# Pair-interaction products split into two column halves of the PE array, with the PSUM gram buffer, its evacuation, the store and the table staging resized to match

A Trainium2 kernel in raw Bass, reviewed for correctness before it was run.

## The reference

~~~python
import numpy as np
import jax
import jax.numpy as jnp
def _softmax(x, axis=-1):
    return jax.nn.softmax(x, axis=axis)
def _gelu(x):
    return jax.nn.gelu(x, approximate=True)
def _silu(x):
    return jax.nn.silu(x)
def _sigmoid(x):
    return jax.nn.sigmoid(x)
def _layernorm(x, axis=-1, eps=1e-05):
    m = jnp.mean(x, axis=axis, keepdims=True)
    v = jnp.var(x, axis=axis, keepdims=True)
    return (x - m) / jnp.sqrt(v + eps)
def _scatter_add(tgt, idx, src, axis=0):
    return tgt.at[idx].add(src)
def _segment_sum(src, seg, n):
    return jax.ops.segment_sum(src, seg, n)
kernel_name = 'mk_dlrm_tower_d1_rec_r8_9b7a50'
def setup_inputs(seed: int=0):
    np.random.seed(seed)
    _w = jnp.asarray
    def _rec_inputs():
        import jax
        import jax.numpy as jnp
        _tk = jax.random.key(seed)
        ids = jnp.stack([jax.random.randint(jax.random.fold_in(_tk, 200 + f), (2048,), 0, v, jnp.int32) for f, v in enumerate([1250, 1250, 125000, 1250, 1000, 1250, 12500, 1000, 1250, 1000, 1250, 1000, 1000, 1250, 1250, 1000, 1250, 12500, 12500, 12500, 1000, 1250, 12500, 1250, 1000, 12500, 12500])], axis=1)
        tbl_0 = 0.05 * jax.random.normal(jax.random.fold_in(_tk, 500 + 0), (1250, 128), jnp.float32)
        tbl_1 = 0.05 * jax.random.normal(jax.random.fold_in(_tk, 500 + 1), (1250, 128), jnp.float32)
        tbl_2 = 0.05 * jax.random.normal(jax.random.fold_in(_tk, 500 + 2), (125000, 128), jnp.float32)
        tbl_3 = 0.05 * jax.random.normal(jax.random.fold_in(_tk, 500 + 3), (1250, 128), jnp.float32)
        tbl_4 = 0.05 * jax.random.normal(jax.random.fold_in(_tk, 500 + 4), (1000, 128), jnp.float32)
        tbl_5 = 0.05 * jax.random.normal(jax.random.fold_in(_tk, 500 + 5), (1250, 128), jnp.float32)
        tbl_6 = 0.05 * jax.random.normal(jax.random.fold_in(_tk, 500 + 6), (12500, 128), jnp.float32)
        tbl_7 = 0.05 * jax.random.normal(jax.random.fold_in(_tk, 500 + 7), (1000, 128), jnp.float32)
        tbl_8 = 0.05 * jax.random.normal(jax.random.fold_in(_tk, 500 + 8), (1250, 128), jnp.float32)
        tbl_9 = 0.05 * jax.random.normal(jax.random.fold_in(_tk, 500 + 9), (1000, 128), jnp.float32)
        tbl_10 = 0.05 * jax.random.normal(jax.random.fold_in(_tk, 500 + 10), (1250, 128), jnp.float32)
        tbl_11 = 0.05 * jax.random.normal(jax.random.fold_in(_tk, 500 + 11), (1000, 128), jnp.float32)
        tbl_12 = 0.05 * jax.random.normal(jax.random.fold_in(_tk, 500 + 12), (1000, 128), jnp.float32)
        tbl_13 = 0.05 * jax.random.normal(jax.random.fold_in(_tk, 500 + 13), (1250, 128), jnp.float32)
        tbl_14 = 0.05 * jax.random.normal(jax.random.fold_in(_tk, 500 + 14), (1250, 128), jnp.float32)
        tbl_15 = 0.05 * jax.random.normal(jax.random.fold_in(_tk, 500 + 15), (1000, 128), jnp.float32)
        tbl_16 = 0.05 * jax.random.normal(jax.random.fold_in(_tk, 500 + 16), (1250, 128), jnp.float32)
        tbl_17 = 0.05 * jax.random.normal(jax.random.fold_in(_tk, 500 + 17), (12500, 128), jnp.float32)
        tbl_18 = 0.05 * jax.random.normal(jax.random.fold_in(_tk, 500 + 18), (12500, 128), jnp.float32)
        tbl_19 = 0.05 * jax.random.normal(jax.random.fold_in(_tk, 500 + 19), (12500, 128), jnp.float32)
        tbl_20 = 0.05 * jax.random.normal(jax.random.fold_in(_tk, 500 + 20), (1000, 128), jnp.float32)
        tbl_21 = 0.05 * jax.random.normal(jax.random.fold_in(_tk, 500 + 21), (1250, 128), jnp.float32)
        tbl_22 = 0.05 * jax.random.normal(jax.random.fold_in(_tk, 500 + 22), (12500, 128), jnp.float32)
        tbl_23 = 0.05 * jax.random.normal(jax.random.fold_in(_tk, 500 + 23), (1250, 128), jnp.float32)
        tbl_24 = 0.05 * jax.random.normal(jax.random.fold_in(_tk, 500 + 24), (1000, 128), jnp.float32)
        tbl_25 = 0.05 * jax.random.normal(jax.random.fold_in(_tk, 500 + 25), (12500, 128), jnp.float32)
        tbl_26 = 0.05 * jax.random.normal(jax.random.fold_in(_tk, 500 + 26), (12500, 128), jnp.float32)
        _rk = jax.random.fold_in(_tk, 7)
        r_bottom_mlp_out = 4.13588e-05 + 0.999923 * jax.random.normal(jax.random.fold_in(_rk, 101), (2048, 128), jnp.float32)
        W_top1 = 0.0405887 * jax.random.normal(jax.random.fold_in(_tk, 801), (607, 512), jnp.float32)
        W_top2 = 0.0441942 * jax.random.normal(jax.random.fold_in(_tk, 802), (512, 256), jnp.float32)
        W_top3 = 0.0625 * jax.random.normal(jax.random.fold_in(_tk, 803), (256, 1), jnp.float32)
        b_top1 = jnp.zeros((512,), jnp.float32)
        b_top2 = jnp.zeros((256,), jnp.float32)
        return (r_bottom_mlp_out, ids, tbl_0, tbl_1, tbl_2, tbl_3, tbl_4, tbl_5, tbl_6, tbl_7, tbl_8, tbl_9, tbl_10, tbl_11, tbl_12, tbl_13, tbl_14, tbl_15, tbl_16, tbl_17, tbl_18, tbl_19, tbl_20, tbl_21, tbl_22, tbl_23, tbl_24, tbl_25, tbl_26, W_top1, b_top1, W_top2, b_top2, W_top3)
    r_bottom_mlp_out, ids, tbl_0, tbl_1, tbl_2, tbl_3, tbl_4, tbl_5, tbl_6, tbl_7, tbl_8, tbl_9, tbl_10, tbl_11, tbl_12, tbl_13, tbl_14, tbl_15, tbl_16, tbl_17, tbl_18, tbl_19, tbl_20, tbl_21, tbl_22, tbl_23, tbl_24, tbl_25, tbl_26, W_top1, b_top1, W_top2, b_top2, W_top3 = _rec_inputs()
    def _L0_rec_setup():
        import jax, jax.numpy as jnp
        import numpy as np
        NUM_FEATURES = 27
        def _tril_indices(F):
            idx = []
            for i in range(F):
                for j in range(i):
                    idx.append(i * F + j)
            return np.asarray(idx, dtype=np.int32)
        TRIL_IDX = _tril_indices(NUM_FEATURES)
        key = jax.random.key(seed)
        k1, k2 = jax.random.split(key)
        B, F, D = (8192, NUM_FEATURES, 128)
        features = jax.random.normal(k1, (B, F, D), dtype=jnp.float32)
        bottom_mlp_out = jax.random.normal(k2, (B, D), dtype=jnp.float32)
        return {'features': features, 'bottom_mlp_out': bottom_mlp_out}
    _L0_rec_all = _L0_rec_setup()
    _L0_rec_in = {k: v for k, v in _L0_rec_all.items() if k in ()}
    del _L0_rec_all
    return {'r_bottom_mlp_out': r_bottom_mlp_out, 'ids': ids, 'tbl_0': tbl_0, 'tbl_1': tbl_1, 'tbl_2': tbl_2, 'tbl_3': tbl_3, 'tbl_4': tbl_4, 'tbl_5': tbl_5, 'tbl_6': tbl_6, 'tbl_7': tbl_7, 'tbl_8': tbl_8, 'tbl_9': tbl_9, 'tbl_10': tbl_10, 'tbl_11': tbl_11, 'tbl_12': tbl_12, 'tbl_13': tbl_13, 'tbl_14': tbl_14, 'tbl_15': tbl_15, 'tbl_16': tbl_16, 'tbl_17': tbl_17, 'tbl_18': tbl_18, 'tbl_19': tbl_19, 'tbl_20': tbl_20, 'tbl_21': tbl_21, 'tbl_22': tbl_22, 'tbl_23': tbl_23, 'tbl_24': tbl_24, 'tbl_25': tbl_25, 'tbl_26': tbl_26, 'W_top1': W_top1, 'b_top1': b_top1, 'W_top2': W_top2, 'b_top2': b_top2, 'W_top3': W_top3}
def reference(r_bottom_mlp_out, ids, tbl_0, tbl_1, tbl_2, tbl_3, tbl_4, tbl_5, tbl_6, tbl_7, tbl_8, tbl_9, tbl_10, tbl_11, tbl_12, tbl_13, tbl_14, tbl_15, tbl_16, tbl_17, tbl_18, tbl_19, tbl_20, tbl_21, tbl_22, tbl_23, tbl_24, tbl_25, tbl_26, W_top1, b_top1, W_top2, b_top2, W_top3):
    import jax
    import jax.numpy as jnp
    def _L0_rec_ref(features, bottom_mlp_out):
        import jax, jax.numpy as jnp
        import numpy as np
        NUM_FEATURES = 27
        def _tril_indices(F):
            idx = []
            for i in range(F):
                for j in range(i):
                    idx.append(i * F + j)
            return np.asarray(idx, dtype=np.int32)
        TRIL_IDX = _tril_indices(NUM_FEATURES)
        B = features.shape[0]
        F = features.shape[1]
        interactions = jnp.einsum('bfd,bgd->bfg', features, features)
        interactions = interactions.reshape(B, F * F)
        x = interactions[:, TRIL_IDX]
        return jnp.concatenate([bottom_mlp_out, x], axis=1)
    e = jnp.stack([tbl_0[ids[:, 0]], tbl_1[ids[:, 1]], tbl_2[ids[:, 2]], tbl_3[ids[:, 3]], tbl_4[ids[:, 4]], tbl_5[ids[:, 5]], tbl_6[ids[:, 6]], tbl_7[ids[:, 7]], tbl_8[ids[:, 8]], tbl_9[ids[:, 9]], tbl_10[ids[:, 10]], tbl_11[ids[:, 11]], tbl_12[ids[:, 12]], tbl_13[ids[:, 13]], tbl_14[ids[:, 14]], tbl_15[ids[:, 15]], tbl_16[ids[:, 16]], tbl_17[ids[:, 17]], tbl_18[ids[:, 18]], tbl_19[ids[:, 19]], tbl_20[ids[:, 20]], tbl_21[ids[:, 21]], tbl_22[ids[:, 22]], tbl_23[ids[:, 23]], tbl_24[ids[:, 24]], tbl_25[ids[:, 25]], tbl_26[ids[:, 26]]], axis=1)
    z = _L0_rec_ref(e, r_bottom_mlp_out)
    z = z.reshape(z.shape[0], -1)
    h = jnp.concatenate([z, r_bottom_mlp_out], axis=1)
    h = jnp.maximum(h @ W_top1 + b_top1, 0.0)
    h = jnp.maximum(h @ W_top2 + b_top2, 0.0)
    y = h @ W_top3
    return y
_drawn_inputs = setup_inputs
def setup_inputs(seed=0):
    import zlib
    import numpy as np
    out = dict(_drawn_inputs(seed))
    spreads = {'b_top1': (0.0, 0.1), 'b_top2': (0.0, 0.1)}
    factors = {'tbl_0': 4.819,
     'tbl_1': 5.021,
     'tbl_2': 4.639,
     'tbl_3': 4.193,
     'tbl_4': 4.854,
     'tbl_5': 4.245,
     'tbl_6': 4.813,
     'tbl_7': 4.144,
     'tbl_8': 4.621,
     'tbl_9': 4.993,
     'tbl_10': 4.418,
     'tbl_11': 4.547,
     'tbl_12': 4.575,
     'tbl_13': 4.317,
     'tbl_14': 4.791,
     'tbl_15': 4.975,
     'tbl_16': 4.67,
     'tbl_17': 4.959,
     'tbl_18': 4.199,
     'tbl_19': 4.349,
     'tbl_20': 4.445,
     'tbl_21': 4.916,
     'tbl_22': 4.785,
     'tbl_23': 4.954,
     'tbl_24': 4.453,
     'tbl_25': 5.05,
     'tbl_26': 4.662}
    for name, (base, spread) in spreads.items():
        noise = np.random.default_rng([zlib.crc32(name.encode()), seed]).standard_normal(out[name].shape)
        drawn = base * np.exp(spread * noise) if base else spread * noise
        out[name] = jnp.asarray(drawn.astype(out[name].dtype))
    for name, factor in factors.items():
        out[name] = (out[name] * factor).astype(out[name].dtype)
    return out
~~~

## The kernel before

This version passed the check below.

~~~python
from contextlib import ExitStack
import concourse.bass as bass
from concourse import mybir
F32 = mybir.dt.float32
F32R = mybir.dt.float32r
I32 = mybir.dt.int32
U32 = mybir.dt.uint32
ALU = mybir.AluOpType
ACT = mybir.ActivationFunctionType
P = 128
QUADS = 4
QS = P // QUADS
HALF = 2 * P
BANK = 512
BANKS = 4
SELECTED = 10
SPAN = 8
RING = 3
TILE_SLOTS = 2
STAGE = 3
def table_chunks(rows):
    chunks = -(-rows // P)
    while rows % chunks:
        chunks += 1
    return rows // chunks, chunks
def dlrm_tower(nc, bottom, ids, sel_ids, gather_tables, select_tables, w_top1, b_top1, w_top2, b_top2, w_top3, out):
    B, D = bottom.shape
    NGA, NSEL = len(gather_tables), len(select_tables)
    NF = NGA + NSEL
    HALVES = B // HALF
    TILES = 2 * HALVES
    PAIRS = NF * (NF - 1) // 2
    H1, H2 = w_top1.shape[1], w_top2.shape[1]
    M1, M2 = H1 // P, H2 // P
    QN = HALF // QUADS
    assert D == P and w_top1.shape[0] == D + PAIRS + D and NF < QS and M1 == 4 and M2 == 2
    NG = NF - 1
    PAIR_ROWS = [min(P, PAIRS - a) for a in range(0, PAIRS, P)]
    CH = len(PAIR_ROWS)
    X_ORDER = [CH] + list(reversed(range(CH)))
    X_ROWS = PAIR_ROWS + [D]
    PACKS = []
    for f in range(1, NF):
        k, g = f * (f - 1) // 2, 0
        while g < f:
            n = min(f - g, P - k % P)
            PACKS.append((f, g, n, k // P, k % P))
            k, g = k + n, g + n
    PACKS.sort(key=lambda pack: -pack[3])
    PACKS_OF = [len([pack for pack in PACKS if pack[3] == c]) for c in range(CH)]
    POOL_PACKS_OF = [len([pack for pack in PACKS[2::3] if pack[3] == c]) for c in range(CH)]
    assert CH == 3
    NGR = -(-NGA // 4)
    GROUPS = [list(range(g * NGA // NGR, (g + 1) * NGA // NGR)) for g in range(NGR)]
    shapes = sorted({t.shape[0] for t in select_tables})
    FOURS = []
    for rows in shapes:
        of_shape = [i for i in range(NSEL) if select_tables[i].shape[0] == rows]
        FOURS += [(of_shape[a:a + 4],) + table_chunks(rows) for a in range(0, len(of_shape), 4)]
    K = FOURS[0][1]
    assert all(k == K for _, k, _ in FOURS) and all(four[-1] - four[0] == len(four) - 1 for four, _, _ in FOURS)
    CHUNKS = [table_chunks(t.shape[0])[1] for t in select_tables]
    CHUNK_AT = [sum(CHUNKS[:i]) for i in range(NSEL)]
    TABLE_ORDER = [i for four, _, _ in FOURS for i in four]
    ONEHOTS = [(j, c) for j, (_, _, chunks) in enumerate(FOURS) for c in range(chunks)]
    ROW_IDS = sorted({c for _, _, c in FOURS})
    ROW_AT = {c: sum(x for x in ROW_IDS if x < c) for c in ROW_IDS}
    NOH = len(ONEHOTS)
    GRAMS = P // QUADS // SPAN
    ROWS = QUADS * NF
    COLS = QUADS * NG
    use, fill, used, upto = {}, {}, [0] * BANKS, {}
    def take(*key):
        n = use["next"] = use.get("next", -1) + 1
        use[key] = (n % BANKS, used[n % BANKS])
        used[n % BANKS] += 1
        if key[0] != "select":
            fill[key] = len(fill) + 1
        upto[key] = list(used)
    def take_mlp(h, *layers):
        for layer in layers:
            for m in range({"mlp1": 2, "mlp2": M2, "mlp3": 1}[layer]):
                take(layer, h, m)
    for h in range(HALVES):
        for j, (four, _, _) in enumerate(FOURS):
            for b in range(-(-len(four) // 2)):
                take("select", h, j, b)
        for g in range(NGR):
            take("rows", 2 * h, g)
        if h:
            take_mlp(h - 1, "mlp1")
        take("bottom", h)
        for g in range(NGR):
            take("rows", 2 * h + 1, g)
        if h:
            take_mlp(h - 1, "mlp2", "mlp3")
    take_mlp(HALVES - 1, "mlp1", "mlp2", "mlp3")
    ids_v = ids.rearrange("(n p) f -> p n f", p=P)
    bottom_v = bottom.rearrange("(m b p) d -> m p b d", b=HALF // P, p=P)
    out_v = out.rearrange("(m s t b) one -> m t s (b one)", s=QUADS, t=2, b=QS)
    grams = nc.dram_tensor("grams", [TILES, QUADS, NF, NG, QS], F32, kind="Internal").ap()
    with ExitStack() as ctx:
        def sb(name, shape, dt=F32):
            return ctx.enter_context(nc.sbuf_tensor(name, shape, dt))
        def sem(name):
            return ctx.enter_context(nc.semaphore(name))
        ident = sb("ident", [P, P])
        row_id = sb("row_id", [P, sum(ROW_IDS)], I32)
        row_idf = sb("row_idf", [P, sum(ROW_IDS)])
        ids_all = sb("ids_all", [P, TILES, NGA], I32)
        ids_bc = sb("ids_bc", [P, NSEL, HALF], I32)
        onehot = sb("onehot", [P, RING, 4 * HALF], F32R)
        tab_hi = sb("tab_hi", [P, sum(CHUNKS), D], F32R)
        tab_lo = sb("tab_lo", [P, sum(CHUNKS), D], F32R)
        emb = sb("emb", [P, TILE_SLOTS, NGA, D])
        embT = sb("embT", [P, 2, P, NF])
        inter = sb("inter", [P, COLS, QS])
        packed = sb("packed", [P, CH, HALF])
        bot = sb("bot", [P, HALF // P, D])
        x_hi = sb("x_hi", [P, CH + 1, HALF], F32R)
        x_lo = sb("x_lo", [P, CH + 1, HALF], F32R)
        w1_hi = sb("w1_hi", [P, CH + 1, H1], F32R)
        w1_lo = sb("w1_lo", [P, CH + 1, H1], F32R)
        w2 = sb("w2", [P, M1, H2])
        w3 = sb("w3", [P, M2])
        b1 = sb("b1", [P, M1])
        b2 = sb("b2", [P, M2])
        h1 = sb("h1", [P, M1, HALF])
        h2 = sb("h2", [P, M2, HALF])
        y = sb("y", [1, HALF])
        longest, short = max(CHUNKS) * D, min(CHUNKS) * D
        whole = inter[:, :, :].rearrange("p c n -> p (c n)")
        stage = [whole[:, 0:longest], h1[:, :, :].rearrange("p m n -> p (m n)"), whole[:, longest:2 * longest]]
        assert 2 * longest <= COLS * QS and short <= M1 * HALF and all(CHUNKS[i] * D <= short for n, i in enumerate(TABLE_ORDER) if n % STAGE == 1)
        w1_raw = [h1[:, :, :].rearrange("p m n -> p (m n)").rearrange("p (c n) -> p c n", n=H1),
                  h2[:, :, :].rearrange("p (o m) n -> p o (m n)", o=1)]
        w1_bot = [packed[:, 0:2, :].rearrange("p c n -> p (c n)"), h2[:, :, :].rearrange("p m n -> p (m n)")]
        work = ctx.enter_context(nc.psum_tensor("work", [P, BANKS, BANK], F32))
        gram = ctx.enter_context(nc.psum_tensor("gram", [P, 2, SPAN, P], F32))
        ids_loaded = [sem("ids_loaded_first"), sem("ids_loaded_rest")]
        ids_bc_loaded = sem("ids_bc_loaded")
        row_id_ready = sem("row_id_ready")
        row_idf_ready = sem("row_idf_ready")
        ident_zeroed = sem("ident_zeroed")
        ident_ready = sem("ident_ready")
        table_staged = [sem(f"table_staged_{i}") for i in range(STAGE)]
        table_hi = sem("table_hi")
        table_lo = sem("table_lo")
        w1_bot_loaded = sem("w1_bot_loaded")
        w1_loaded = sem("w1_loaded")
        w1_bot_summed = sem("w1_bot_summed")
        w1_hi_ready = sem("w1_hi_ready")
        w1_split = sem("w1_split")
        weights_loaded = sem("weights_loaded")
        gathered = [[sem(f"gathered_{t}_{g}") for g in range(NGR)] for t in range(TILE_SLOTS)]
        onehot_ready = sem("onehot_ready")
        onehot_used = sem("onehot_used")
        filled = sem("filled")
        freed = [sem(f"freed_{b}") for b in range(BANKS)]
        grammed = sem("grammed")
        extracted = sem("extracted")
        stored = sem("stored")
        packs_loaded = [sem(f"packs_loaded_{c}") for c in range(CH)]
        packs_pool = [sem(f"packs_pool_{c}") for c in range(CH)]
        packed_hi_ready = sem("packed_hi_ready")
        packed_split = sem("packed_split")
        bot_loaded = sem("bot_loaded")
        bottom_hi_ready = sem("bottom_hi_ready")
        y_stored = sem("y_stored")
        block = ctx.enter_context(nc.Block())
        def bank(*key):
            return work[:, use[key][0], :]
        def is_filled(eng, *key):
            eng.wait_ge(filled, fill[key])
        def is_freed(eng, *key):
            eng.wait_ge(freed[use[key][0]], use[key][1] + 1)
        def freeing(*key):
            return freed[use[key][0]]
        def by_tile(*key):
            return bank(*key)[:, 0:HALF].rearrange("d (s t b) -> d t s b", s=QUADS, t=2)
        def load_packs(eng, t, packs, loaded):
            for f, g, n, c, k in packs:
                eng.dma_start(packed[k:k + n, c, t % 2 * P:(t % 2 + 1) * P].rearrange("k (s n) -> k s n", s=QUADS),
                              grams[t, :, f, g:g + n, :].rearrange("s k n -> k s n")).then_inc(loaded[c], 16)
        @block.sync
        def _(sp):
            sp.dma_start(ids_all[:, 0:2, :], ids_v[:, 0:2, :]).then_inc(ids_loaded[0], 16)
            for n, i in enumerate(TABLE_ORDER):
                if n >= STAGE:
                    sp.wait_ge(table_lo, n - STAGE + 1)
                k, chunks = table_chunks(select_tables[i].shape[0])
                for part in (slice(0, k // 16 * 16), slice(k // 16 * 16, k)):
                    sp.dma_start(stage[n % STAGE][part, 0:chunks * D],
                                 select_tables[i].rearrange("(p c) d -> p (c d)", c=chunks)[part, :]).then_inc(table_staged[n % STAGE], 16)
                if n == 0:
                    sp.dma_start(ids_bc[:, :, :], sel_ids[0].to_broadcast([P, NSEL, HALF])).then_inc(ids_bc_loaded, 16)
                if n == 1:
                    sp.dma_start(ids_all[:, 2:, :], ids_v[:, 2:, :]).then_inc(ids_loaded[1], 16)
            sp.dma_start(bot[:, :, :], bottom_v[0]).then_inc(bot_loaded, 16)
            sp.wait_ge(w1_split, 1)
            for c, k in enumerate(PAIR_ROWS):
                sp.dma_start(w1_raw[c // 2][0:k, c % 2, :], w_top1[D + c * P:D + c * P + k, :]).then_inc(w1_loaded, 16)
            def store(t):
                sp.wait_ge(extracted, (t + 1) * GRAMS)
                for q in range(QUADS):
                    sp.dma_start(grams[t, q, 1:NF, :, :], inter[q * NF + 1:(q + 1) * NF, q * NG:(q + 1) * NG, :]).then_inc(stored, 16)
                sp.wait_ge(stored, 16 * QUADS * (t + 1))
            for h in range(HALVES):
                if h + 1 < HALVES:
                    sp.wait_ge(onehot_ready, (h + 1) * NOH)
                    sp.dma_start(ids_bc[:, :, :], sel_ids[h + 1].to_broadcast([P, NSEL, HALF])).then_inc(ids_bc_loaded, 16)
                store(2 * h)
                if h:
                    sp.wait_ge(packed_split, CH * h)
                load_packs(sp, 2 * h, PACKS, packs_loaded)
                if h + 1 < HALVES:
                    is_filled(sp, "bottom", h)
                    sp.dma_start(bot[:, :, :], bottom_v[h + 1]).then_inc(bot_loaded, 16)
                store(2 * h + 1)
                load_packs(sp, 2 * h + 1, PACKS if h + 1 < HALVES else PACKS[0::3], packs_loaded)
            sp.wait_ge(y_stored, 16 * HALVES)
        @block.gpsimd
        def _(pool):
            for c in ROW_IDS:
                pool.iota(row_id[:, ROW_AT[c]:ROW_AT[c] + c], pattern=[[1, c]], base=0, channel_multiplier=c).then_inc(row_id_ready, 1)
            pool.wait_ge(ident_zeroed, 1)
            pool.affine_select(out=ident[:, :], in_=ident[:, :], compare_op=ALU.not_equal, fill=1.0,
                               base=0, pattern=[[-1, P]], channel_multiplier=1).then_inc(ident_ready, 1)
            pool.wait_ge(ids_loaded[0], 16)
            for t in range(TILES):
                if t == 2:
                    pool.wait_ge(ids_loaded[1], 16)
                for g, features in enumerate(GROUPS):
                    if t >= TILE_SLOTS:
                        is_filled(pool, "rows", t - TILE_SLOTS, g)
                    for f in features:
                        pool.indirect_dma_start(
                            out=emb[:, t % TILE_SLOTS, f, :], out_offset=None, in_=gather_tables[f],
                            in_offset=bass.IndirectOffsetOnAxis(ap=ids_all[:, t, f:f + 1].bitcast(U32), axis=0),
                        ).then_inc(gathered[t % TILE_SLOTS][g], 16)
            pool.wait_ge(packed_split, CH * (HALVES - 1))
            pool.wait_ge(stored, 16 * QUADS * TILES)
            load_packs(pool, TILES - 1, PACKS[2::3], packs_pool)
        @block.tensor
        def _(pe):
            def take_bank(*key):
                b, n = use[key]
                if n:
                    pe.wait_ge(freed[b], n)
                return work[:, b, :]
            def select(h, j):
                four, k, chunks = FOURS[j]
                banks = [take_bank("select", h, j, b) for b in range(-(-len(four) // 2))]
                for c in range(chunks):
                    at = h * NOH + ONEHOTS.index((j, c))
                    pe.wait_ge(onehot_ready, at + 1)
                    for i, f in enumerate(four):
                        if h == 0 and c == 0:
                            pe.wait_ge(table_lo, TABLE_ORDER.index(f) + 1)
                        out = banks[i // 2][:, i % 2 * HALF:(i % 2 + 1) * HALF]
                        for part in (tab_hi, tab_lo):
                            mm = nc.tensor.matmul(out, part[0:k, CHUNK_AT[f] + c, :], onehot[0:k, at % RING, i * HALF:(i + 1) * HALF],
                                                  start=(c == 0 and i % 2 == 0 and part is tab_hi),
                                                  stop=(c == chunks - 1 and part is tab_lo), skip_group_check=True)
                    mm.then_inc(onehot_used, 1)
            def rows(t):
                for g, features in enumerate(GROUPS):
                    pe.wait_ge(gathered[t % TILE_SLOTS][g], (t // TILE_SLOTS + 1) * 16 * len(features))
                    out = take_bank("rows", t, g)
                    for j, f in enumerate(features):
                        last = nc.tensor.transpose(out[:, j * P:(j + 1) * P], emb[:, t % TILE_SLOTS, f, :], ident[:, :])
                    last.then_inc(filled, 1)
            def products(t, us):
                for b, n in enumerate(upto["rows", t, NGR - 1]):
                    pe.wait_ge(freed[b], n)
                for u in us:
                    n = t * GRAMS + u
                    if n >= 2:
                        pe.wait_ge(extracted, n - 1)
                    for q in range(SPAN):
                        a = (u * SPAN + q) * QUADS
                        four = embT[:, t % 2, a:a + QUADS, :]
                        last = nc.tensor.matmul(gram[0:ROWS, n % 2, q, 0:COLS], four.rearrange("d s f -> d (s f)"),
                                                four[:, :, 0:NG], start=True, stop=True)
                    last.then_inc(grammed, 1)
            def bottom_rows(h):
                pe.wait_ge(bot_loaded, (h + 1) * 16)
                out = take_bank("bottom", h)
                for b in range(HALF // P):
                    last = nc.tensor.transpose(out[:, b * P:(b + 1) * P], bot[:, b, :], ident[:, :])
                last.then_inc(filled, 1)
            def mlp1(h):
                if h == 0:
                    pe.wait_ge(w1_split, 3)
                blocks = [take_bank("mlp1", h, m // 2)[:, m % 2 * HALF:(m % 2 + 1) * HALF] for m in range(M1)]
                for n, c in enumerate(X_ORDER):
                    k = X_ROWS[c]
                    if c == CH:
                        is_freed(pe, "bottom", h)
                    else:
                        pe.wait_ge(packed_split, h * CH + n)
                    for m, out in enumerate(blocks):
                        cols = slice(m * P, (m + 1) * P)
                        nc.tensor.matmul(out, w1_hi[0:k, c, cols], x_hi[0:k, c, :], start=(n == 0 and m % 2 == 0), stop=False, skip_group_check=True)
                        nc.tensor.matmul(out, w1_hi[0:k, c, cols], x_lo[0:k, c, :], start=False, stop=False, skip_group_check=True)
                        last = nc.tensor.matmul(out, w1_lo[0:k, c, cols], x_hi[0:k, c, :], start=False, stop=(n == CH), skip_group_check=True)
                        if n == CH and m % 2:
                            last.then_inc(filled, 1)
            def mlp2(h):
                if h == 0:
                    pe.wait_ge(weights_loaded, 16 * 4)
                for m in range(M2):
                    out = take_bank("mlp2", h, m)[:, 0:HALF]
                    for c in range(M1):
                        if m == 0:
                            is_freed(pe, "mlp1", h, c // 2)
                        last = nc.tensor.matmul(out, w2[:, c, m * P:(m + 1) * P], h1[:, c, :], start=(c == 0), stop=(c == M1 - 1))
                    last.then_inc(filled, 1)
            def mlp3(h):
                out = take_bank("mlp3", h, 0)[0:1, 0:HALF]
                for c in range(M2):
                    is_freed(pe, "mlp2", h, c)
                    last = nc.tensor.matmul(out, w3[:, c:c + 1], h2[:, c, :], start=(c == 0), stop=(c == M2 - 1))
                last.then_inc(filled, 1)
            pe.wait_ge(ident_ready, 1)
            for h in range(HALVES):
                for j in range(len(FOURS)):
                    select(h, j)
                rows(2 * h)
                products(2 * h, range(GRAMS))
                if h:
                    mlp1(h - 1)
                bottom_rows(h)
                rows(2 * h + 1)
                if h:
                    mlp2(h - 1)
                products(2 * h + 1, range(2))
                if h:
                    mlp3(h - 1)
                products(2 * h + 1, range(2, GRAMS))
            mlp1(HALVES - 1)
            mlp2(HALVES - 1)
            mlp3(HALVES - 1)
        def rows_out(eng, copy, t, g):
            f, k = GROUPS[g][0], len(GROUPS[g])
            is_filled(eng, "rows", t, g)
            copy(embT[:, t % 2, :, f:f + k],
                 bank("rows", t, g)[:, 0:k * P].rearrange("d (f n) -> d n f", n=P)).then_inc(freeing("rows", t, g), 1)
        @block.vector
        def _(dve):
            dve.memset(ident[:, :], 0.0).then_inc(ident_zeroed, 1)
            dve.wait_ge(row_id_ready, len(ROW_IDS))
            nc.vector.tensor_copy(row_idf[:, :], row_id[:, :]).then_inc(row_idf_ready, 1)
            dve.wait_ge(row_idf_ready, 1)
            def split_table(n):
                i = TABLE_ORDER[n]
                rows = slice(CHUNK_AT[i], CHUNK_AT[i] + CHUNKS[i])
                dve.wait_ge(table_hi, n + 1)
                nc.vector.tensor_tensor(tab_lo[0:K, rows, :].rearrange("p c d -> p (c d)"), stage[n % STAGE][0:K, 0:CHUNKS[i] * D],
                                        tab_hi[0:K, rows, :].rearrange("p c d -> p (c d)").bitcast(F32), ALU.subtract).then_inc(table_lo, 1)
            def one_hot(h, n):
                j, c = ONEHOTS[n]
                four, k, chunks = FOURS[j]
                at = h * NOH + n
                if n == 0:
                    dve.wait_ge(ids_bc_loaded, 16 * (h + 1))
                if at >= RING:
                    dve.wait_ge(onehot_used, at - RING + 1)
                nc.vector.tensor_scalar(onehot[0:k, at % RING, 0:len(four) * HALF],
                                        ids_bc[0:k, four[0]:four[-1] + 1, :].rearrange("p i n -> p (i n)"),
                                        row_idf[0:k, ROW_AT[chunks] + c:ROW_AT[chunks] + c + 1], None, ALU.is_equal).then_inc(onehot_ready, 1)
            def split_w1_bottom():
                dve.wait_ge(w1_bot_loaded, 32)
                nc.vector.tensor_tensor(w1_bot[0], w1_bot[0], w1_bot[1], ALU.add).then_inc(w1_bot_summed, 1)
                dve.wait_ge(w1_bot_summed, 1)
                nc.vector.tensor_copy(w1_hi[:, CH, :], w1_bot[0]).then_inc(w1_hi_ready, 1)
                dve.wait_ge(w1_hi_ready, 1)
                nc.vector.tensor_tensor(w1_lo[:, CH, :], w1_bot[0], w1_hi[:, CH, :].bitcast(F32), ALU.subtract).then_inc(w1_split, 1)
            def split_w1():
                dve.wait_ge(w1_loaded, 16 * CH)
                parts = [(PAIR_ROWS[1], slice(0, 2), w1_raw[0]), (PAIR_ROWS[2], slice(2, 3), w1_raw[1])]
                for k, cs, raw in parts:
                    nc.vector.tensor_copy(w1_hi[0:k, cs, :], raw[0:k, :, :]).then_inc(w1_hi_ready, 1)
                for n, (k, cs, raw) in enumerate(parts):
                    dve.wait_ge(w1_hi_ready, n + 2)
                    nc.vector.tensor_tensor(w1_lo[0:k, cs, :], raw[0:k, :, :], w1_hi[0:k, cs, :].bitcast(F32), ALU.subtract).then_inc(w1_split, 1)
            def split_packed(h):
                for n, c in enumerate(X_ORDER[1:]):
                    k = X_ROWS[c]
                    dve.wait_ge(packed_hi_ready, h * CH + n + 1)
                    nc.vector.tensor_tensor(x_lo[0:k, c, :], packed[0:k, c, :], x_hi[0:k, c, :].bitcast(F32), ALU.subtract).then_inc(packed_split, 1)
            def split_bottom(h):
                dve.wait_ge(bottom_hi_ready, h + 1)
                nc.vector.tensor_tensor(x_lo[:, CH, :].rearrange("d (t s b) -> d t s b", t=2, s=QUADS), by_tile("bottom", h),
                                        x_hi[:, CH, :].bitcast(F32).rearrange("d (t s b) -> d t s b", t=2, s=QUADS), ALU.subtract).then_inc(freeing("bottom", h), 1)
            tables = 0
            for h in range(HALVES):
                for n in range(NOH):
                    if h == 0 and ONEHOTS[n][1] == 0:
                        for _ in FOURS[ONEHOTS[n][0]][0]:
                            split_table(tables)
                            tables += 1
                    one_hot(h, n)
                for g in range(1, NGR, 2):
                    rows_out(dve, nc.vector.tensor_copy, 2 * h, g)
                if h:
                    split_packed(h - 1)
                else:
                    split_w1_bottom()
                    split_w1()
                split_bottom(h)
                for g in range(1, NGR, 2):
                    rows_out(dve, nc.vector.tensor_copy, 2 * h + 1, g)
            split_packed(HALVES - 1)
        @block.scalar
        def _(act):
            for n, i in enumerate(TABLE_ORDER):
                rows = slice(CHUNK_AT[i], CHUNK_AT[i] + CHUNKS[i])
                act.wait_ge(table_staged[n % STAGE], 32 * (n // STAGE + 1))
                nc.scalar.copy(tab_hi[0:K, rows, :].rearrange("p c d -> p (c d)"), stage[n % STAGE][0:K, 0:CHUNKS[i] * D]).then_inc(table_hi, 1)
            act.dma_start(w1_bot[0], w_top1[0:D, :]).then_inc(w1_bot_loaded, 16)
            act.dma_start(w1_bot[1], w_top1[D + PAIRS:, :]).then_inc(w1_bot_loaded, 16)
            act.dma_start(w2[:, :, :], w_top2.rearrange("(c p) n -> p c n", p=P)).then_inc(weights_loaded, 16)
            with nc.allow_non_contiguous_dma(reason="a few hundred elements"):
                act.dma_start(w3[:, :], w_top3.rearrange("(c p) one -> p (c one)", p=P)).then_inc(weights_loaded, 16)
                act.dma_start(b1[:, :], b_top1.rearrange("(c p) -> p c", p=P)).then_inc(weights_loaded, 16)
                act.dma_start(b2[:, :], b_top2.rearrange("(c p) -> p c", p=P)).then_inc(weights_loaded, 16)
            def select_out(h, j):
                four, k, chunks = FOURS[j]
                act.wait_ge(onehot_used, h * NOH + max(x for x, one in enumerate(ONEHOTS) if one[0] == j) + 1)
                for b in range(-(-len(four) // 2)):
                    two = four[2 * b:2 * b + 2]
                    f, n = NGA + two[0], len(two)
                    nc.scalar.copy(embT[:, :, :, f:f + n], bank("select", h, j, b)[:, 0:n * HALF].rearrange("d (f i p) -> d i p f", f=n, p=P)
                                   ).then_inc(freeing("select", h, j, b), 1)
            def extract(t, u):
                n = t * GRAMS + u
                act.wait_ge(grammed, n + 1)
                if t:
                    act.wait_ge(stored, 16 * QUADS * t)
                nc.scalar.copy(inter[0:ROWS, :, u * SPAN:(u + 1) * SPAN],
                               gram[0:ROWS, n % 2, :, 0:COLS].rearrange("f q g -> f g q")).then_inc(extracted, 1)
            def round_packed(h):
                if h:
                    is_filled(act, "mlp1", h - 1, 1)
                for c in X_ORDER[1:]:
                    k = X_ROWS[c]
                    by_pool = POOL_PACKS_OF[c] if h + 1 == HALVES else 0
                    act.wait_ge(packs_loaded[c], 16 * (2 * PACKS_OF[c] * (h + 1) - by_pool))
                    if by_pool:
                        act.wait_ge(packs_pool[c], 16 * by_pool)
                    nc.scalar.copy(x_hi[0:k, c, :], packed[0:k, c, :]).then_inc(packed_hi_ready, 1)
            def round_bottom(h):
                is_filled(act, "bottom", h)
                nc.scalar.copy(x_hi[:, CH, :].rearrange("d (t s b) -> d t s b", t=2, s=QUADS), by_tile("bottom", h)).then_inc(bottom_hi_ready, 1)
            def relu1(h):
                if h == 0:
                    act.wait_ge(weights_loaded, 16 * 4)
                for m in range(M1):
                    if m % 2 == 0:
                        is_filled(act, "mlp1", h, m // 2)
                    last = nc.scalar.activation(h1[:, m, :], bank("mlp1", h, m // 2)[:, m % 2 * HALF:(m % 2 + 1) * HALF], ACT.Relu, bias=b1[:, m:m + 1])
                    if m % 2:
                        last.then_inc(freeing("mlp1", h, m // 2), 1)
            def relu2(h):
                for m in range(M2):
                    is_filled(act, "mlp2", h, m)
                    nc.scalar.activation(h2[:, m, :], bank("mlp2", h, m)[:, 0:HALF], ACT.Relu, bias=b2[:, m:m + 1]).then_inc(freeing("mlp2", h, m), 1)
            def result(h):
                is_filled(act, "mlp3", h, 0)
                if h:
                    act.wait_ge(y_stored, 16 * h)
                nc.scalar.copy(y[:, :], bank("mlp3", h, 0)[0:1, 0:HALF]).then_inc(freeing("mlp3", h, 0), 1)
                is_freed(act, "mlp3", h, 0)
                act.dma_start(out_v[h], y[:, :].rearrange("o (t s b) -> o t s b", t=2, s=QUADS)).then_inc(y_stored, 16)
            for h in range(HALVES):
                if h:
                    act.wait_ge(grammed, 2 * h * GRAMS)
                for j in range(len(FOURS)):
                    select_out(h, j)
                for g in range(0, NGR, 2):
                    rows_out(act, nc.scalar.copy, 2 * h, g)
                extract(2 * h, 0)
                if h:
                    round_packed(h - 1)
                for u in range(1, GRAMS):
                    extract(2 * h, u)
                if h:
                    relu1(h - 1)
                round_bottom(h)
                for g in range(0, NGR, 2):
                    rows_out(act, nc.scalar.copy, 2 * h + 1, g)
                if h:
                    relu2(h - 1)
                for u in range(GRAMS):
                    extract(2 * h + 1, u)
                    if h and u == 1:
                        result(h - 1)
            last = HALVES - 1
            act.wait_ge(packed_split, CH * last)
            act.wait_ge(stored, 16 * QUADS * TILES)
            load_packs(act, TILES - 1, PACKS[1::3], packs_loaded)
            round_packed(last)
            relu1(last)
            relu2(last)
            result(last)
NF = 27
D = 128
def kernel(**inputs):
    import numpy as _np
    import concourse.bacc as _bacc
    from concourse import mybir as _mybir
    from concourse.bass_utils import run_bass_kernel_spmd as _run
    nc = _bacc.Bacc("TRN2", target_bir_lowering=False, num_devices=1)
    arrays = {}
    def take(name, a):
        a = _np.ascontiguousarray(a)
        arrays[f"in_{name}"] = a
        return nc.dram_tensor(f"in_{name}", a.shape, _mybir.dt.from_np(a.dtype), kind="ExternalInput").ap()
    by_rows = sorted(range(NF), key=lambda f: (inputs[f"tbl_{f}"].shape[0], f))
    selected = sorted(by_rows[:SELECTED])
    gathered = sorted(by_rows[SELECTED:])
    order = gathered + selected
    w = _np.asarray(inputs["W_top1"])
    pairs = [(max(order[f], order[g]), min(order[f], order[g])) for f in range(NF) for g in range(f)]
    at = [D + a * (a - 1) // 2 + b for a, b in pairs]
    w = _np.concatenate([w[:D], w[_np.array(at)], w[D + len(at):]])
    ids = _np.asarray(inputs["ids"])
    ids = ids.reshape(-1, QUADS, HALF // P, QS, NF).transpose(0, 2, 3, 1, 4).reshape(ids.shape)
    sel_ids = ids[:, selected].reshape(-1, HALF, SELECTED).transpose(0, 2, 1)
    sel_ids = _np.concatenate([sel_ids, _np.zeros_like(sel_ids[:1])])[:, None]
    args = [take("bottom", inputs["r_bottom_mlp_out"]), take("ids", ids[:, gathered]), take("sel_ids", sel_ids),
            [take(f"tbl_{f}", inputs[f"tbl_{f}"]) for f in gathered],
            [take(f"tbl_{f}", inputs[f"tbl_{f}"]) for f in selected], take("W_top1", w)]
    args += [take(n, inputs[n]) for n in ("b_top1", "W_top2", "b_top2", "W_top3")]
    out = nc.dram_tensor("out_0", (ids.shape[0], 1), F32, kind="ExternalOutput").ap()
    dlrm_tower(nc, *args, out)
    r = _run(nc, [arrays], core_ids=[0])
    return r.results[0]["out_0"]
~~~

## The change

The interaction step multiplied four samples at a time into a 108 × 104 block of which only the four diagonal blocks are used. This version multiplies two samples at a time and puts the two products side by side in the PE array, with outputs at PSUM partitions 0 and 64. Each product becomes 54 × 52, which halves the streamed columns, the gram PSUM footprint and the ScalarE evacuation. `inter` shrinks with it and can no longer host the table staging, so a separate `stages` tensor takes that role.

~~~diff
--- before.py
+++ after.py
@@ -66,10 +66,12 @@
     ROW_IDS = sorted({c for _, _, c in FOURS})
     ROW_AT = {c: sum(x for x in ROW_IDS if x < c) for c in ROW_IDS}
     NOH = len(ONEHOTS)
     GRAMS = P // QUADS // SPAN
-    ROWS = QUADS * NF
-    COLS = QUADS * NG
+    TWO = QUADS // 2
+    SIDE = P // 2
+    ROWS = SIDE + TWO * NF
+    COLS = TWO * NG
     use, fill, used, upto = {}, {}, [0] * BANKS, {}
     def take(*key):
         n = use["next"] = use.get("next", -1) + 1
         use[key] = (n % BANKS, used[n % BANKS])
@@ -114,8 +116,9 @@
         tab_lo = sb("tab_lo", [P, sum(CHUNKS), D], F32R)
         emb = sb("emb", [P, TILE_SLOTS, NGA, D])
         embT = sb("embT", [P, 2, P, NF])
         inter = sb("inter", [P, COLS, QS])
+        stages = sb("stages", [P, 2 * max(CHUNKS) * D])
         packed = sb("packed", [P, CH, HALF])
         bot = sb("bot", [P, HALF // P, D])
         x_hi = sb("x_hi", [P, CH + 1, HALF], F32R)
         x_lo = sb("x_lo", [P, CH + 1, HALF], F32R)
@@ -128,16 +131,15 @@
         h1 = sb("h1", [P, M1, HALF])
         h2 = sb("h2", [P, M2, HALF])
         y = sb("y", [1, HALF])
         longest, short = max(CHUNKS) * D, min(CHUNKS) * D
-        whole = inter[:, :, :].rearrange("p c n -> p (c n)")
-        stage = [whole[:, 0:longest], h1[:, :, :].rearrange("p m n -> p (m n)"), whole[:, longest:2 * longest]]
-        assert 2 * longest <= COLS * QS and short <= M1 * HALF and all(CHUNKS[i] * D <= short for n, i in enumerate(TABLE_ORDER) if n % STAGE == 1)
+        stage = [stages[:, 0:longest], h1[:, :, :].rearrange("p m n -> p (m n)"), stages[:, longest:2 * longest]]
+        assert short <= M1 * HALF and all(CHUNKS[i] * D <= short for n, i in enumerate(TABLE_ORDER) if n % STAGE == 1)
         w1_raw = [h1[:, :, :].rearrange("p m n -> p (m n)").rearrange("p (c n) -> p c n", n=H1),
                   h2[:, :, :].rearrange("p (o m) n -> p o (m n)", o=1)]
         w1_bot = [packed[:, 0:2, :].rearrange("p c n -> p (c n)"), h2[:, :, :].rearrange("p m n -> p (m n)")]
         work = ctx.enter_context(nc.psum_tensor("work", [P, BANKS, BANK], F32))
-        gram = ctx.enter_context(nc.psum_tensor("gram", [P, 2, SPAN, P], F32))
+        gram = ctx.enter_context(nc.psum_tensor("gram", [P, 2, SPAN, SIDE], F32))
         ids_loaded = [sem("ids_loaded_first"), sem("ids_loaded_rest")]
         ids_bc_loaded = sem("ids_bc_loaded")
         row_id_ready = sem("row_id_ready")
         row_idf_ready = sem("row_idf_ready")
@@ -202,9 +204,10 @@
                 sp.dma_start(w1_raw[c // 2][0:k, c % 2, :], w_top1[D + c * P:D + c * P + k, :]).then_inc(w1_loaded, 16)
             def store(t):
                 sp.wait_ge(extracted, (t + 1) * GRAMS)
                 for q in range(QUADS):
-                    sp.dma_start(grams[t, q, 1:NF, :, :], inter[q * NF + 1:(q + 1) * NF, q * NG:(q + 1) * NG, :]).then_inc(stored, 16)
+                    row, col = q // TWO * SIDE + q % TWO * NF, q % TWO * NG
+                    sp.dma_start(grams[t, q, 1:NF, :, :], inter[row + 1:row + NF, col:col + NG, :]).then_inc(stored, 16)
                 sp.wait_ge(stored, 16 * QUADS * (t + 1))
             for h in range(HALVES):
                 if h + 1 < HALVES:
                     sp.wait_ge(onehot_ready, (h + 1) * NOH)
@@ -278,11 +281,12 @@
                     if n >= 2:
                         pe.wait_ge(extracted, n - 1)
                     for q in range(SPAN):
                         a = (u * SPAN + q) * QUADS
-                        four = embT[:, t % 2, a:a + QUADS, :]
-                        last = nc.tensor.matmul(gram[0:ROWS, n % 2, q, 0:COLS], four.rearrange("d s f -> d (s f)"),
-                                                four[:, :, 0:NG], start=True, stop=True)
+                        for side in range(2):
+                            two = embT[:, t % 2, a + side * TWO:a + (side + 1) * TWO, :]
+                            last = nc.tensor.matmul(gram[side * SIDE:side * SIDE + TWO * NF, n % 2, q, 0:COLS], two.rearrange("d s f -> d (s f)"),
+                                                    two[:, :, 0:NG], start=True, stop=True)
                     last.then_inc(grammed, 1)
             def bottom_rows(h):
                 pe.wait_ge(bot_loaded, (h + 1) * 16)
                 out = take_bank("bottom", h)
~~~

## The check

The check is the build for the chip, then a run in the instruction-level simulator with its race detector on. The run must end, and the outputs must be finite and agree with the reference within bounds. The ways it can end:

A. it passes
B. a data race: two accesses to the same memory (SBUF, PSUM or DRAM) that nothing orders, a PSUM bank conflict among them
C. a semaphore race: a wait that different increments can meet, or an increment or clear that is not ordered with a wait and can change what the wait sees
D. deadlock or hang: instructions wait on each other for ever, whether the build finds the cycle, the simulator stops, or the run times out
E. NaN or inf turns up in an output or on the way
F. wrong values: finite, but they differ from the reference by more than the check allows
G. a read of memory that was never written or still holds another tile's data, or an access out of bounds
H. the build refuses the kernel: no space, an operand or instruction that the hardware rules do not allow, or a check of the builder such as low-precision accumulation
I. the chip stops the program with an error

## The review, before the run

**Evacuation of `gram` (riskiest).** `SIDE` is 64 and `TWO * NF` is 54, so `ROWS = SIDE + TWO * NF` is 118. The matmuls write `gram[side * SIDE:side * SIDE + TWO * NF, ...]`, which is partitions 0–53 and 64–117. `extract` reads `gram[0:ROWS, n % 2, :, 0:COLS]`, which is partitions 0–117 in one ScalarE copy.

Partitions 54–63 lie inside that read, and no instruction writes them. `gram` has its own PSUM banks, there is no memset, and no other tensor aliases it. A 54-column matmul leaves the rest of its quadrant's data untouched (the Trainium skill, "PSUM — Partial Sum Buffer").

The first `extract(0, 0)` therefore reads ten partitions × 8 × 52 words that were never written, which the simulator holds as NaN, and copies them into `inter[54:64]`. The store never picks those rows up, so the final output would stay clean. The fault is the read itself. The old layout had no gap, since `ROWS` was 108 and all 108 rows were written. Elsewhere the kernel cuts operands to the written rows (`[0:K]`, `[0:k]`).

**Store indices.** `row, col` gives (0, 0), (27, 26), (64, 0) and (91, 26) for q = 0..3. The rows read are 1–26, 28–53, 65–90 and 92–117, all written. Row s·27+f and column s·26+g match the matmul's `(s f)` and `[:, :, 0:NG]`. Sample `a + side*2 + s` is q = 2·side + s, the same order as before. Safe.

**PSUM banks.** `work` takes four banks. `gram` is 2 × 8 × 64 × 4 B = 4096 B, so each parity is exactly one bank. PE fills parity n only after `pe.wait_ge(extracted, n - 1)`, which covers the evacuation of n−2. ScalarE may then be reading only the other parity's bank. No conflict.

**Accumulation bits.** Each product is one matmul with `start=True, stop=True`. Clearing bits over the bank for the next q leaves data intact, and the two sides use different quadrants. Safe.

**Semaphore counts.** `last` is still the final matmul of the unit (side 1, q = 7), so `grammed` rises once per unit. Matmuls complete in program order, so this covers side 0. `extracted` is 4 per tile and `stored` is 4 × 16 per tile, both unchanged.

**Reuse of `inter`.** `extract` waits for `stored` ≥ 64·t before overwriting the previous tile's rows. Unchanged.

**Staging.** `stages` is written only by SP and read by ScalarE and VectorE. `sp.wait_ge(table_lo, n - STAGE + 1)` still guards the reuse. The longest table is 10 chunks, so the two slots take 2 × 1280 words and the slices fit. `stage[1]` remains in `h1`, and 8 × 128 = 1024 words fit there.

**SBUF space.** `inter` loses 6656 B per partition and `stages` adds 10240 B. The whole set comes to about 212,208 B, against 208 KiB = 212,992 B. This is tight, with roughly 780 B for alignment and constants, but it appears to fit.

**Legality.** Output starts of 0 and 64 with 54 columns each fit 64-column tiles, and the operands are plain F32. The 118-partition ScalarE copy starts at 0. The access shapes [118, 52, 8] agree on both sides.

**Numerics.** Each useful product has the same contraction over 128 elements as before.

The place that deserves the least trust is the single evacuation across the 54–63 gap. It could be reported as an uninitialised read or as a NaN on the way. It is harmless only if the simulator lets unused NaN rows through.

Chances: A 24%, B 2%, C 1%, D 1%, E 25%, F 1%, G 41%, H 4%, I 1%.

Forecast: G.

## The result

The version read memory that it had not written, or went out of bounds.

~~~text
RuntimeError: Attempt to read data for psum tensor gram (id: 2) accessed memory that's partially uninitialized
~~~

## The repair

A later version passed the same check. Against the failing version:

~~~diff
--- before.py
+++ after.py
@@ -145,6 +145,7 @@
         row_idf_ready = sem("row_idf_ready")
         ident_zeroed = sem("ident_zeroed")
         ident_ready = sem("ident_ready")
+        gram_zeroed = sem("gram_zeroed")
         table_staged = [sem(f"table_staged_{i}") for i in range(STAGE)]
         table_hi = sem("table_hi")
         table_lo = sem("table_lo")
@@ -278,6 +279,8 @@
                     pe.wait_ge(freed[b], n)
                 for u in us:
                     n = t * GRAMS + u
+                    if n == 0:
+                        pe.wait_ge(gram_zeroed, 1)
                     if n >= 2:
                         pe.wait_ge(extracted, n - 1)
                     for q in range(SPAN):
@@ -353,6 +356,7 @@
         @block.vector
         def _(dve):
             dve.memset(ident[:, :], 0.0).then_inc(ident_zeroed, 1)
+            dve.memset(gram[P // QUADS:SIDE, :, :, :], 0.0).then_inc(gram_zeroed, 1)
             dve.wait_ge(row_id_ready, len(ROW_IDS))
             nc.vector.tensor_copy(row_idf[:, :], row_id[:, :]).then_inc(row_idf_ready, 1)
             dve.wait_ge(row_idf_ready, 1)
~~~

## Which parts matter

Each of these was run through the same check:

- only the part of the repair at lines 148 to 148 (from `table_staged = [sem(f"table_staged_{i}") for i in range(STAGE)]`) of the failing version: read memory that it had not written, or went out of bounds, as before
- the repair without its part at lines 281 to 281 (from `if n >= 2:`) of the failing version: passed the check
- the repair without its part at lines 356 to 356 (from `dve.wait_ge(row_id_ready, len(ROW_IDS))`) of the failing version: deadlocked ("DeadlockException: Deadlock detected! / simulate(): machine quiescent with 51 timeline(s) still parked — deadlock: /   core 0 I-1796: parked on DeviceAcquire { device: Engine { engine: PE, component: WAIT_STAGE }, role: OTHER, parts: DeviceParts { mask: 65535, mode: 0 } }")

## Why

**The fault.** The change moved the second pair of samples to PSUM partition 64 (`SIDE = P // 2`), so the rows that are written no longer adjoin. Each product writes `gram[side * SIDE:side * SIDE + TWO * NF, n % 2, q, 0:COLS]`. With `TWO * NF` = 54, that is partitions 0–53 for side 0 and 64–117 for side 1.

`ROWS = SIDE + TWO * NF` is 118, and `extract` still evacuates in one copy that reads `gram[0:ROWS, n % 2, :, 0:COLS]`, partitions 0–117. Partitions 54–63 lie inside the read, and nothing in the failing version writes them. Before the change `ROWS` was 4 × 27 = 108, and one matmul wrote all 108 rows.

**How the message comes about.** `extract` is the only reader of `gram`. In code order its first call is `extract(2 * h, 0)` with h = 0, so n = 0 and the parity is 0. `act.wait_ge(grammed, n + 1)` holds it until all eight q of that unit are written on both sides.

All 52 columns of the 108 product rows are then valid. The remaining 10 partitions × 8 × 52 = 4160 words are not. That fits "partially uninitialized" for tensor `gram`. The message names neither partitions nor an instruction; the arithmetic leaves no other gap.

**What the repair does.** The working line is `dve.memset(gram[P // QUADS:SIDE, :, :, :], 0.0)`. It writes partitions 32–63 of both parities over all columns, which contains the gap. Once is enough, because every product uses `start=True` and writes only its own rows. Rows 54–63 keep their zeros, while rows 32–53 are overwritten by side 0.

The memset must precede the first product, since it also covers rows 32–53. That is the purpose of `pe.wait_ge(gram_zeroed, 1)` at n = 0.

**What the runs of parts show.**
- With only the semaphore declared, the run fails as before, so the declaration cures nothing by itself.
- Without the PE wait, the check passes, so that wait is not needed for it. The code already gives an order. The memset is the second instruction of the vector block, and PE's first `select` waits on `table_lo` and `onehot_ready`, which later VectorE instructions raise. PE reaches its first product only after that.
- Without the memset, the run deadlocks. PE's wait on `gram_zeroed` remains in `products`, and the only instruction that would raise it, early in the vector block, is gone. PE parks before its first product. This run does not test the read itself, because it never gets that far.

So the memset, with the semaphore it increments, is the cure, and the wait makes an existing order explicit.

**Cure or silence.** The values in rows 54–63 never mattered. The store reads `inter` rows 1–26, 28–53, 65–90 and 92–117. The memset makes the read defined without changing any output. Two copies cut to the written rows would remove the read instead, at the price of another ScalarE instruction per unit (not run).

The evidence does not settle why the memset starts at partition 32 and not at 54, nor whether a memset of only the ten rows would build.

## On a chip

Probably harmless there, though not run on a chip: the copy would carry whatever PSUM last held into `inter[54:64]`, which no store reads. This rests on the code for the unused rows and on the Trainium skill's "PSUM — Partial Sum Buffer", by which a new process reads zeros and later kernels inherit old data with no reset; that page lists no error for reading such bytes.

## The review in hindsight

The review was right in cause and letter. The deciding step was to set the written ranges beside the read range: "partitions 0–53 and 64–117" against "partitions 0–117", and then "Partitions 54–63 lie inside that read, and no instruction writes them". It also saw that the old layout of 108 rows had no gap, which explains why the unchanged `extract` line became wrong.

The other suspicions it closed (store indices, banks, counts, space) agree with the repaired version, which left all of them alone and passed.

Its main hesitation was the split of chances, with A at 24% and E at 25%. It weighed whether the simulator might let unused rows through. The run shows that a partly unwritten PSUM read is refused at the read, whether or not the values are used later.

## What to carry to other kernels

When outputs are moved to aligned partition starts such as 0 and 64, compare the union of the written rows with the range of every later read; a single copy spanning both blocks also reads the padding between them. Look at consumers whose lines did not change but whose bounds are computed from a changed constant. Rows that are never used downstream still count as a read here, so give the padding a defined value before the first product (one zeroing was enough here, because no later instruction writes those rows). If a wait is added for that memset, keep the instruction that raises it, since the wait alone deadlocked.
